# A change to a kernel

A Trainium2 kernel in raw Bass. Each change is traced through the code before it is run; then its result is given, and at the end why.

## The inputs

From the reference program:

~~~python
kernel_name = 'mk_macaron_d1_jaxref_r8_828cc2'
~~~

The reference program's inputs, by name, type and shape:

~~~text
L0_attn_x: float32 [2, 1024, 128]
L0_attn_W_q: float32 [128, 128]
L0_attn_W_k: float32 [128, 128]
L0_attn_W_v: float32 [128, 128]
L0_attn_W_o: float32 [128, 128]
L0_ffn_w_gate: float32 [352, 128]
L0_ffn_w_up: float32 [352, 128]
L0_ffn_w_down: float32 [128, 352]
~~~

## The kernel

This version passes the check below. Parts that the changes do not touch are left out, as marked.

~~~python
from contextlib import ExitStack
import numpy as np
import concourse.bass as bass
from concourse import mybir
ALU = mybir.AluOpType
ACT = mybir.ActivationFunctionType
AX = mybir.AxisListType
F32 = mybir.dt.float32
BF16 = mybir.dt.bfloat16
U32 = mybir.dt.uint32
I32 = mybir.dt.int32
P = 128
B, L, D = 2, 1024, 128
NT = L // P
H, DH = 16, 8
F = 352
QB = 16
G = 4
NG = H // G
FP = 88
FJ = 2 * F // FP
FK = [128, 128, F - 256]
QT = 4
QC = QT * P
SLOTS = 2
NS = 2
KR = 9 * DH
HR = 3 * DH
RT = H * HR // P
KS = KR + 3
VG = G * DH
VB = NG * NT * VG
EPS = 1e-5
SM_SCALE = 1.0 / float(np.sqrt(DH))
NORM_LIMIT = 28.0 * 2.0 / SM_SCALE
PRED = float(np.float32(1.0 - 2.0 ** -24))
EXP_BITS = 0x7F800000
HALF_BIT = 0x00400000
class Chain:
    def __init__(self, engine, sem):
        self.engine, self.sem, self.before, self.n = engine, sem, 0, 0
        engine.sem_clear(sem)
    def wait(self, lane=0):
        if self.n:
            self.engine.wait_ge(self.sem, self.before + lane + 1)
    def step(self, lanes, op):
        for k, lane in enumerate(lanes):
            self.wait(k)
            op(lane).then_inc(self.sem, 1)
        self.before, self.n = self.n, self.n + len(lanes)
def program(nc, x, wgu, wd, wqkv, wo, rope, ident, ident16, ones16, out):
    ctx = ExitStack()
    with ctx:
        def sb(name, shape, dt=F32):
            return ctx.enter_context(nc.sbuf_tensor(name, shape, dt))
        def sem(name):
            return ctx.enter_context(nc.semaphore(name))
        parts_dram = nc.dram_tensor("parts_dram", [2, B * H * HR, L], BF16, kind="Internal").ap()
        shift_dram = nc.dram_tensor("shift_dram", [3, B * H, L], BF16, kind="Internal").ap()
        X = sb("X", [P, (B * NT + 3) * D])
        wgu_sb = sb("wgu_sb", [FP, FJ * D])
        wd_sb = sb("wd_sb", [P, F])
# ... lines 63 to 71 left out
        wt0 = sb("wt0", [P, FJ * D])
        wt1 = sb("wt1", [P, FJ * D])
        wscale = sb("wscale", [P, 2, 64])
# ... lines 75 to 78 left out
        xn = sb("xn", [P, NS, D])
# ... lines 80 to 101 left out
        V = sb("V", [P, B * VB])
# ... lines 103 to 108 left out
        A = sb("A", [P, B * NT * D])
# ... lines 110 to 114 left out
        ps = [ctx.enter_context(nc.psum_tensor(f"ps{i}", [P, 2, 512], F32)) for i in range(4)]
        x_loaded, w_loaded, const_loaded = sem("x_loaded"), sem("w_loaded"), sem("const_loaded")
        w_chain, wq_ready, wT_psum, wT_copied = sem("w_chain"), sem("wq_ready"), sem("wT_psum"), sem("wT_copied")
        consts_set = sem("consts_set")
        a_chain, b_chain, c_chain, d_chain = sem("a_chain"), sem("b_chain"), sem("c_chain"), sem("d_chain")
        xn_ready = sem("xn_ready")
        moments_ready, rstd_chain, rstd_ready = sem("moments_ready"), sem("rstd_chain"), sem("rstd_ready")
        xq_ready, xqT_psum, xqT_ready, g_ready = sem("xq_ready"), sem("xqT_psum"), sem("xqT_ready"), sem("g_ready")
        u_ready, gu_used = sem("u_ready"), sem("gu_used")
        th_ready, hq_ready, hT_psum, hT_ready, y_ready = sem("th_ready"), sem("hq_ready"), sem("hT_psum"), sem("hT_ready"), sem("y_ready")
        x_updated = sem("x_updated")
        moments2_ready, rstd2_ready = sem("moments2_ready"), sem("rstd2_ready")
        xn2_ready, xn2T_psum, xn2T_ready, qkv_ready = sem("xn2_ready"), sem("xn2T_psum"), sem("xn2T_ready"), sem("qkv_ready")
        qk_ready, v_copied, split_chain, parts_ready = sem("qk_ready"), sem("v_copied"), sem("split_chain"), sem("parts_ready")
# ... lines 129 to 136 left out
        norm_max_ready, norm_maxT_psum, norm_top_ready = sem("norm_max_ready"), sem("norm_maxT_psum"), sem("norm_top_ready")
        choice_ready = sem("choice_ready")
        head_loaded = [sem(f"head_loaded{b}") for b in range(B)]
        head_scores = [sem(f"head_scores{b}") for b in range(B)]
        head_maxima = [sem(f"head_maxima{b}") for b in range(B)]
        head_split, head_stored = [sem(f"head_split{b}") for b in range(B)], [sem(f"head_stored{b}") for b in range(B)]
        head_chain = sem("head_chain")
        block = ctx.enter_context(nc.Block())
        def tile(at):
            return bass.ds(at * D, D)
        def copy_on(engine, out, in_):
            return engine.copy(out, in_) if engine is nc.scalar else engine.tensor_copy(out, in_)
        def quantise(v, chain, lanes):
            def blocks(t):
                return t.rearrange("p (b k) -> p b k", k=QB)
            def wide(a):
                return a.unsqueeze(2).to_broadcast([a.shape[0], a.shape[1], QB])
            chain.step(lanes, lambda a: v.tensor_reduce(a[2], blocks(a[0]), AX.X, ALU.max, apply_absolute_value=True))
            chain.step(lanes, lambda a: v.tensor_scalar(a[2], a[2], 1.0 / 6.0, a[6], ALU.mult, ALU.max))
            chain.step(lanes, lambda a: v.reciprocal(a[3], a[2]))
            chain.step(lanes, lambda a: v.tensor_tensor(blocks(a[4]), blocks(a[0]), wide(a[3]), ALU.mult))
            chain.step(lanes, lambda a: v.tensor_scalar(a[5].bitcast(U32), a[4].bitcast(U32), EXP_BITS, HALF_BIT,
                                                        ALU.bitwise_and, ALU.bitwise_or))
            chain.step(lanes, lambda a: v.tensor_scalar(a[5], a[5], 1.5, 2.0 ** 22, ALU.max, ALU.mult))
            chain.step(lanes, lambda a: v.scalar_tensor_tensor(out=a[4], in0=a[4], scalar=PRED, in1=a[5],
                                                               op0=ALU.mult, op1=ALU.add))
            chain.step(lanes, lambda a: v.tensor_tensor(a[4], a[4], a[5], ALU.subtract))
            for k, a in enumerate(lanes):
                chain.wait(k)
                v.tensor_tensor(blocks(a[1]), blocks(a[4]), wide(a[2]), ALU.mult).then_inc(a[7], 1)
        def a_stats(v, at, s):
            c = Chain(v, a_chain)
            c.step([0], lambda _: v.bn_stats(stats[:, s, :], X[:, tile(at)]))
            c.wait()
            v.bn_aggr(moments[:, s, :], stats[:, s, :]).then_inc(moments_ready, 1)
        def a_lane(s):
            return (xn[:, s, :], xn[:, s, :], bscale_a[:, s, 0, :], bscale_a[:, s, 1, :], xn[:, s, :], magic_a[:, s, :],
                    1e-12, xq_ready)
        def b_lane(s):
            n = F // QB
            return (th[:, s, :], hq[:, s, :], bscale[:, s, 0, 0:n], bscale[:, s, 1, 0:n], th[:, s, :], magic[:, s, :],
                    2e-12, hq_ready)
        def a_normalise(v, at, f, s):
            v.wait_ge(rstd_ready, f + 1)
            v.tensor_scalar(xn[:, s, :], X[:, tile(at)], moments[:, s, 0:1], rstd[:, s, 1:2],
                            ALU.subtract, ALU.mult).then_inc(xn_ready, 1)
        def a_quantise(v, at, f, s):
            c = Chain(v, a_chain)
            a_normalise(v, at, f, s)
            v.wait_ge(xn_ready, f + 1)
            quantise(v, c, [a_lane(s)])
        def pool_rstd(g, f, s, m, r, stats_ready, chain, ready):
            g.wait_ge(stats_ready, f + 1)
            g.tensor_tensor(r[:, s, 0:1], m[:, s, 1:2], eps[:, :], ALU.add).then_inc(chain, 1)
            g.wait_ge(chain, f + 1)
            g.tensor_tensor(r[:, s, 1:2], r[:, s, 0:1], minus_half[:, :], ALU.pow).then_inc(ready, 1)
        def a_transpose(pe, f, s, bank):
            pe.wait_ge(xq_ready, f + 1)
            pe.transpose(bank[:, 0:P], xn[:, s, :], id32[:, :]).then_inc(xqT_psum, 1)
        def a_copy(e, f, s, bank):
            e.wait_ge(xqT_psum, f + 1)
            copy_on(e, xT[:, s, :], bank[:, 0:P]).then_inc(xqT_ready, 1)
        def a_gate(pe, f, s, bank):
            pe.wait_ge(xqT_ready, f + 1)
            pe.matmul(bank[:, 0:F], xT[:, s, :], wguT[:, 0:F], start=True, stop=True).then_inc(g_ready, 1)
        def a_up(pe, f, s, bank):
            pe.matmul(bank[:, 0:F], xT[:, s, :], wguT[:, F:2 * F], start=True, stop=True).then_inc(u_ready, 1)
        def b_tanh(a, f, s, bank):
            a.wait_ge(g_ready, f + 1)
            a.activation(th[:, s, :], bank[:, 0:F], ACT.Tanh, scale=0.5).then_inc(th_ready, 1)
        def b_products(v, c, f, s, banks):
            v.wait_ge(th_ready, f + 1)
            c.step([0], lambda _: v.scalar_tensor_tensor(out=th[:, s, :], in0=th[:, s, :], scalar=1.0,
                                                         in1=banks[:, 0, 0:F], op0=ALU.add, op1=ALU.mult))
            v.wait_ge(u_ready, f + 1)
            c.wait()
            v.tensor_tensor(th[:, s, :], th[:, s, :], banks[:, 1, 0:F], ALU.mult).then_inc(gu_used, 1)
        def b_hidden(v, f, s, banks):
            b_products(v, Chain(v, b_chain), f, s, banks)
            c = Chain(v, a_chain)
            v.wait_ge(gu_used, f + 1)
            quantise(v, c, [b_lane(s)])
        def b_hidden_a_quantise(v, f, s, banks, at2, f2, s2, between=None):
            b_products(v, Chain(v, b_chain), f, s, banks)
            a_normalise(v, at2, f2, s2)
            if between:
                between()
            c = Chain(v, a_chain)
            v.wait_ge(gu_used, f + 1)
            v.wait_ge(xn_ready, f2 + 1)
            quantise(v, c, [b_lane(s), a_lane(s2)])
        def b_transpose(pe, f, s, bank):
            pe.wait_ge(hq_ready, f + 1)
            for k, kk in enumerate(FK):
                last = pe.transpose(bank[0:kk, k * P:(k + 1) * P], hq[:, s, k * P:k * P + kk], id32[:, :])
            last.then_inc(hT_psum, 1)
        def b_copy(e, f, s, bank):
            e.wait_ge(hT_psum, f + 1)
            copy_on(e, hT[:, s, 0:2, :], bank[:, 0:2 * P].rearrange("p (k n) -> p k n", k=2)).then_inc(hT_ready, 1)
            copy_on(e, hT[0:FK[2], s, 2, :], bank[0:FK[2], 2 * P:3 * P]).then_inc(hT_ready, 1)
        def b_down(pe, f, s, bank):
            pe.wait_ge(hT_ready, 2 * f + 2)
            for k, kk in enumerate(FK):
                last = pe.matmul(bank[:, 0:D], hT[0:kk, s, k, :], wdT[0:kk, k, :], start=(k == 0), stop=(k == 2))
            last.then_inc(y_ready, 1)
        def b_residual(v, at, f, bank):
            v.wait_ge(y_ready, f + 1)
            return v.scalar_tensor_tensor(out=X[:, tile(at)], in0=bank[:, 0:D], scalar=0.25, in1=X[:, tile(at)],
                                          op0=ALU.mult, op1=ALU.add)
        def c_normalise(v, at, f, s, bank):
            c = Chain(v, c_chain)
            c.step([0], lambda _: b_residual(v, at, f, bank))
            c.step([0], lambda _: v.bn_stats(stats2[:, s, :], X[:, tile(at)]))
            c.wait()
            v.bn_aggr(moments2[:, s, :], stats2[:, s, :]).then_inc(moments2_ready, 1)
        def c_apply(v, at, f, s):
            v.wait_ge(rstd2_ready, f + 1)
            v.tensor_scalar(xn2[:, s, :], X[:, tile(at)], moments2[:, s, 0:1], rstd2[:, s, 1:2],
                            ALU.subtract, ALU.mult).then_inc(xn2_ready, 1)
        def c_transpose(pe, f, s, bank):
            pe.wait_ge(xn2_ready, f + 1)
            pe.transpose(bank[:, 0:P], xn2[:, s, :], id32[:, :]).then_inc(xn2T_psum, 1)
        def c_copy(e, f, s, bank):
            e.wait_ge(xn2T_psum, f + 1)
            copy_on(e, xT2[:, s, :], bank[:, 0:P]).then_inc(xn2T_ready, 1)
        def c_project(pe, f, s, bank):
            pe.wait_ge(xn2T_ready, f + 1)
            pe.matmul(bank[:, 0:3 * D], xT2[:, s, :], wqkv_sb[:, :], start=True, stop=True).then_inc(qkv_ready, 1)
        def d_rope(v, b, t, f, s, bank):
            c = Chain(v, d_chain)
            v.wait_ge(qkv_ready, f + 1)
            half = DH // 2
            qk = bank[:, 0:2 * D].rearrange("p (h r d) -> p h r d", r=2, d=half)
            sin_part = qk_sin[:, s, :].rearrange("p (h r d) -> p h r d", r=2, d=half)
            def table(k, n):
                return rope_sb[:, bass.ds(t * 16 + k * half, n)].unsqueeze(1).to_broadcast([P, 2 * H, n])
            v.tensor_tensor(sin_part[:, :, 0, :], qk[:, :, 1, :], table(3, half), ALU.mult).then_inc(d_chain, 1)
            v.tensor_tensor(sin_part[:, :, 1, :], qk[:, :, 0, :], table(2, half), ALU.mult).then_inc(d_chain, 1)
            v.tensor_tensor(qk_cos[:, s, :].rearrange("p (h d) -> p h d", d=DH),
                            bank[:, 0:2 * D].rearrange("p (h d) -> p h d", d=DH), table(0, DH),
                            ALU.mult).then_inc(d_chain, 1)
            dst = V[:, bass.ds(b * VB, VB)].rearrange("p (g c) -> p g c", g=NG)[:, :, bass.ds(t * VG, VG)]
            v.tensor_copy(dst, bank[:, 2 * D:3 * D].rearrange("p (g c) -> p g c", g=NG)).then_inc(v_copied, 1)
            v.wait_ge(d_chain, 3)
            v.tensor_tensor(qk_cos[:, s, :], qk_cos[:, s, :], qk_sin[:, s, :], ALU.add).then_inc(qk_ready, 1)
        def d_norms(v, i, f, s):
            v.wait_ge(squares_ready, f + 1)
            v.tensor_reduce(norms[:, bass.ds(i, 1), :].rearrange("p a h -> p (a h)"),
                            qk_sin[:, s, :].rearrange("p (h d) -> p h d", d=DH), AX.X, ALU.add).then_inc(norms_ready, 1)
        def d_squares(g, f, s):
            g.wait_ge(qk_ready, f + 1)
            g.tensor_tensor(qk_sin[:, s, :], qk_cos[:, s, :], qk_cos[:, s, :], ALU.mult).then_inc(squares_ready, 1)
        def d_split(g, i, f, s, between=None):
            def part(k):
                return parts[:, s, :, k, :]
            def wide(t):
                return t[:, s, :].rearrange("p (h d) -> p h d", d=DH)
            c = Chain(g, split_chain)
            c.step([0], lambda _: g.tensor_copy(part(0), wide(qk_cos)))
            if between:
                between()
            c.step([0], lambda _: g.tensor_tensor(wide(rest), wide(qk_cos), part(0), ALU.subtract))
            c.step([0], lambda _: g.tensor_copy(part(1), wide(rest)))
            c.step([0], lambda _: g.tensor_tensor(wide(rest), wide(rest), part(1), ALU.subtract))
            c.wait()
            g.tensor_copy(part(2), wide(rest)).then_inc(parts_ready, 1)
            g.wait_ge(norms_ready, f + 1)
            g.tensor_tensor(shift16[:, s, :], norms[:, bass.ds(i, 1), 0:H].rearrange("p a h -> p (a h)"),
                            minus_half[:, 0:1].to_broadcast([P, H]), ALU.mult).then_inc(parts_ready, 1)
        def d_transpose(pe, f, s, bank):
            pe.wait_ge(parts_ready, 2 * f + 2)
            dst = bank.bitcast(BF16)
            rows = parts[:, s, :, :, :].rearrange("p h k d -> p (h k d)")
            for k in range(2 * RT):
                pe.transpose(dst[:, k * P:(k + 1) * P], rows[:, k * P:(k + 1) * P], id16[:, :])
            pe.transpose(dst[0:H, 2 * RT * P:(2 * RT + 1) * P], shift16[:, s, :], id16[:, :]).then_inc(partsT_psum, 1)
        def d_copy(a, i, f, bank):
            a.wait_ge(partsT_psum, f + 1)
            src = bank.bitcast(BF16)
            a.copy(partsT[:, bass.ds(i, 1), :, :].rearrange("p o k n -> p (o k) n"),
                   src[:, 0:2 * RT * P].rearrange("p (k n) -> p k n", n=P)).then_inc(partsT_ready, 1)
            a.copy(shiftT[:, bass.ds(i, 1), :].rearrange("p o n -> p (o n)"),
                   src[0:H, 2 * RT * P:(2 * RT + 1) * P]).then_inc(partsT_ready, 1)
        def d_store(sp, b, t, i):
            sp.wait_ge(partsT_ready, 2 * i + 2)
            cols = bass.ds(t * P, P)
            src = partsT[:, bass.ds(i, 1), :, :].rearrange("p o k n -> p (o k) n")
            for qk in range(2):
                dst = parts_dram[qk, bass.ds(b * (H * HR), H * HR), cols].rearrange("(k p) n -> p k n", p=P)
                sp.dma_start(dst, src[:, qk * RT:(qk + 1) * RT, :]).then_inc(parts_stored, 16)
            dst = shift_dram[0, bass.ds(b * H, H), cols]
            sp.dma_start(dst, shiftT[:, bass.ds(i, 1), :].rearrange("p o n -> p (o n)")).then_inc(parts_stored, 16)
        def w_stage(g, i, s):
            g.tensor_copy(A_stage[:, s, :], A[:, tile(i)]).then_inc(staged, 1)
        def w_transpose(pe, i, s, bank):
            pe.wait_ge(staged, i + 1)
            pe.transpose(bank[:, 0:P], A_stage[:, s, :], id32[:, :]).then_inc(aT_psum, 1)
        def w_copy(a, i, s, bank):
            a.wait_ge(aT_psum, i + 1)
            a.copy(xT2[:, s, :], bank[:, 0:P]).then_inc(aT_ready, 1)
        def w_project(pe, i, s, bank):
            pe.wait_ge(aT_ready, i + 1)
            pe.matmul(bank[:, 0:D], xT2[:, s, :], wo_sb[:, :], start=True, stop=True).then_inc(ao_ready, 1)
        def w_residual(v, at, i, s, bank):
            c = Chain(v, a_chain)
            v.wait_ge(ao_ready, i + 1)
            c.step([0], lambda _: v.tensor_tensor(X[:, tile(at)], X[:, tile(at)], bank[:, 0:D], ALU.add))
            c.step([0], lambda _: v.bn_stats(stats[:, s, :], X[:, tile(at)]))
            c.wait()
            v.bn_aggr(moments[:, s, :], stats[:, s, :]).then_inc(moments_ready, 1)
        def over_tiles(engine, step, first, last):
            for t in range(first, 2):
                step(t, t % 2)
            with engine.Fori(0, last // 2 - 1) as r:
                for k in range(2):
                    step(r * 2 + (2 + k), k)
        LAST_F = B * NT + NT + 2
        ATTN_FREE = 2
        UNITS = 2 * NG
        PER_LOOP = 4
        misc = ps[3]
        @block.sync
        def _(sp):
# ... lines 360 to 362 left out
            sp.dma_start(wgu_sb[:, :].rearrange("p (j k) -> p j k", j=FJ),
                         wgu.rearrange("(j p) k -> p j k", p=FP)).then_inc(w_loaded, 16)
            sp.dma_start(wd_sb[:, :], wd).then_inc(w_loaded, 16)
            sp.wait_ge(zeros_ready, 1)
            for k in range(1, 3):
# ... lines 368 to 372 left out
            def load_group(n, par):
                def rows(qk, r0, count):
                    view = parts_dram[qk, bass.ds(n * (G * HR), G * HR), :]
                    return view.rearrange("(h r) n -> r h n", r=HR)[r0:r0 + count]
                for j in range(3):
                    sp.dma_start(Kop[par][j * HR:(j + 1) * HR, :, :], rows(1, 0, HR)).then_inc(ops_loaded[par], 16)
                    for i in range(3):
                        r0 = j * HR + i * DH
                        sp.dma_start(Qop[par][r0:r0 + DH, :, :], rows(0, j * DH, DH)).then_inc(ops_loaded[par], 16)
                sp.dma_start(Qop[par][KR:KS, :, :], shift_dram[:, bass.ds(n * G, G), :]).then_inc(ops_loaded[par], 16)
# ... lines 383 to 436 left out
        def _(g):
            g.memset(zeros16[:, :], 0.0).then_inc(zeros_ready, 1)
            g.memset(minus_half[:, :], -0.5).then_inc(consts_set, 1)
            g.memset(eps[:, :], EPS).then_inc(consts_set, 1)
            g.memset(X[:, 0:D], 0.0).then_inc(consts_set, 1)
            g.memset(X[:, (B * NT + 1) * D:(B * NT + 3) * D], 0.0).then_inc(consts_set, 1)
            for par in range(2):
                g.memset(Vop[par][:, :, :, :], 1.0).then_inc(consts_set, 1)
            g.wait_ge(consts_set, 6)
            def rstd_1(f, s):
                pool_rstd(g, f, s, moments, rstd, moments_ready, rstd_chain, rstd_ready)
            def rstd_2(f, s):
                pool_rstd(g, f, s, moments2, rstd2, moments2_ready, rstd2_chain, rstd2_ready)
            rstd_1(0, 0)
            rstd_1(1, 1)
            rstd_1(2, 0)
            rstd_2(0, 0)
            rstd_1(3, 1)
            def tile_step(t, k):
                d_squares(g, t - 2, k)
                d_split(g, t - 2, t - 2, k, between=lambda: (rstd_2(t - 1, 1 - k), rstd_1(t + 2, k)))
            over_tiles(g, tile_step, 2, NT)
            for t in range(NT - 2, NT):
                d_squares(g, t, t % 2)
                d_split(g, t, t, t % 2, between=lambda: rstd_2(t + 1, (t + 1) % 2))
            def group_v(n, par):
                g.wait_ge(pv_done, n * (2 * NT) + SLOTS)
                src = V[:, bass.ds(n * (NT * VG), NT * VG)].rearrange("p (t h d) -> p t h d", t=NT, h=G)
                g.tensor_copy(Vop[par][:, :, :, 0:DH], src).then_inc(vop_ready, 1)
            g.wait_ge(v_copied, NT)
            with g.Fori(0, 2) as m:
                for k in range(PER_LOOP):
                    if k % 2 == 0:
                        group_v(m * 2 + k // 2, k // 2)
                    U = m * PER_LOOP + k
                    d_squares(g, U + NT, k % 2)
                    rstd_1(U + (NT + 2), k % 2)
                    d_split(g, U + NT, U + NT, k % 2)
                    rstd_2(U + (NT + 1), (k + 1) % 2)
            g.wait_ge(v_copied, B * NT)
            g.wait_ge(attn_ready, ATTN_FREE + UNITS)
            with g.Fori(0, 2) as m:
                for k in range(PER_LOOP):
                    if k % 2 == 0:
                        group_v(m * 2 + (NG + k // 2), k // 2)
                    U = m * PER_LOOP + k
                    w_stage(g, U, k % 2)
                    rstd_1(U + (B * NT + 2), k % 2)
            g.wait_ge(attn_ready, ATTN_FREE + 2 * UNITS)
            for j in range(3):
                w_stage(g, NT + j, j % 2)
                rstd_1(LAST_F + j, j % 2)
            def last_step(t, k):
                w_stage(g, t + (NT + 3), (k + 1) % 2)
                rstd_1(t + (LAST_F + 3), (k + 1) % 2)
            over_tiles(g, last_step, 0, NT - 4)
            last_step(NT - 4, 0)
        @block.vector
        def _(v):
            wc = Chain(v, w_chain)
            v.wait_ge(w_loaded, 32)
            quantise(v, wc, [(wgu_sb[:, :], wgu_sb[:, :], wscale[0:FP, 0, :], wscale[0:FP, 1, :], wt0[0:FP, :],
                              wt1[0:FP, :], 1e-12, wq_ready)])
            v.wait_ge(wq_ready, 1)
            wc = Chain(v, w_chain)
            quantise(v, wc, [(wd_sb[:, :], wd_sb[:, :], wscale[:, 0, 0:F // QB], wscale[:, 1, 0:F // QB],
                              wt0[:, 0:F], wt1[:, 0:F], 1e-12, wq_ready)])
            v.wait_ge(x_loaded, 16 * B)
            v.wait_ge(const_loaded, 16 * 5)
            for t in range(2):
                a_stats(v, 1 + t, t)
            for t in range(2):
                a_normalise(v, 1 + t, t, t)
            c = Chain(v, a_chain)
            v.wait_ge(xn_ready, 2)
            quantise(v, c, [a_lane(0), a_lane(1)])
            def tile_step(t, k, first=False):
                a_stats(v, t + 3, k)
                b_hidden_a_quantise(v, t, k, ps[k], t + 3, t + 2, k,
                                    between=None if first else lambda: c_apply(v, t, t - 1, 1 - k))
                if not first:
                    d_rope(v, 0, t - 1, t - 1, 1 - k, ps[2 + (1 - k)][:, 1, :])
                c_normalise(v, t + 1, t, k, ps[k][:, 1, :])
                if not first:
                    d_norms(v, t - 1, t - 1, 1 - k)
            tile_step(0, 0, first=True)
            over_tiles(v, tile_step, 1, NT)
            b_products(v, Chain(v, b_chain), NT, 0, ps[0])
            c_apply(v, NT, NT - 1, 1)
            c = Chain(v, a_chain)
            v.wait_ge(gu_used, NT + 1)
            quantise(v, c, [b_lane(0)])
            d_rope(v, 0, NT - 1, NT - 1, 1, ps[3][:, 1, :])
            d_norms(v, NT - 1, NT - 1, 1)
            c_normalise(v, NT + 1, NT, 0, ps[0][:, 1, :])
            def choose_shift(b):
                v.wait_ge(norms_ready, (b + 1) * NT)
                v.tensor_reduce(norm_max[:, b:b + 1], norms[:, b * NT:(b + 1) * NT, :], AX.XY,
                                ALU.max).then_inc(norm_max_ready, 1)
                v.wait_ge(norm_maxT_psum, b + 1)
                v.tensor_reduce(norm_top[:, b:b + 1], misc[0:1, 1, 0:P], AX.X, ALU.max).then_inc(norm_top_ready, 1)
                v.wait_ge(norm_top_ready, b + 1)
                v.tensor_scalar(by_maximum[:, b:b + 1], norm_top[:, b:b + 1], NORM_LIMIT, None,
                                ALU.is_gt).then_inc(choice_ready, 1)
                v.wait_ge(choice_ready, b + 1)
                with v.If(v.value_load(by_maximum[0:1, b:b + 1]) > 0):
                    with v.Fori(0, H) as h:
                        for t in range(NT):
                            v.wait_ge(head_scores[b], h * NT + (t + 1))
                            v.tensor_reduce(row_max[:, t:t + 1], ps[t % 2][:, :, :], AX.XY,
                                            ALU.max).then_inc(head_maxima[b], 1)
                        c = Chain(v, head_chain)
                        v.wait_ge(head_maxima[b], h * NT + NT)
                        c.step([0], lambda _: v.tensor_scalar(row_max[:, :], row_max[:, :], -1.0, None, ALU.mult))
                        for k in range(2):
                            c.step([0], lambda _: v.tensor_copy(row_max16[:, k, :], row_max[:, :]))
                            c.step([0], lambda _: v.tensor_tensor(row_max[:, :], row_max[:, :], row_max16[:, k, :],
                                                                  ALU.subtract))
                        c.wait()
                        v.tensor_copy(row_max16[:, 2, :], row_max[:, :]).then_inc(head_split[b], 1)
            choose_shift(0)
            def copy_o(u, qc):
                v.wait_ge(pv_done, u * NT + (SLOTS + NT))
                v.tensor_copy(Osb[:, qc, :], ps[2][:, qc, :]).then_inc(o_copied, 1)
            def divide(b, t0, grp, u, qc):
                v.wait_ge(oT_psum, u + 1)
                o = ps[2][:, qc, :].rearrange("p (t h c) -> p t h c", t=QT, h=G)
                rd = rden[:, qc, :].rearrange("p (t h o) -> p t h o", t=QT, o=1)
                v.reciprocal(rd, o[:, :, :, DH:DH + 1]).then_inc(o_chain, 1)
                v.wait_ge(o_chain, u + 1)
                dst = A[:, bass.ds(b * (NT * D) + qc * (QT * D), QT * D)].rearrange("p (t c) -> p t c", t=QT)
                dst = dst[:, :, bass.ds(grp * VG, VG)].rearrange("p t (h d) -> p t h d", h=G)
                v.tensor_tensor(dst, o[:, :, :, 0:DH], rd.to_broadcast([P, QT, G, DH]),
                                ALU.mult).then_inc(attn_ready, 1)
            with v.Fori(0, 2) as m:
                for k in range(PER_LOOP):
                    U = m * PER_LOOP + k
                    c_apply(v, U + (NT + 1), U + NT, k % 2)
                    if k:
                        copy_o(U - 1, (k - 1) % 2)
                    c_copy(v, U + NT, k % 2, misc[:, 1, :])
                    a_copy(v, U + (NT + 1), (k + 1) % 2, misc[:, 0, :])
                    d_rope(v, 1, U, U + NT, k % 2, misc[:, 1, :])
                    a_stats(v, U + (NT + 3), k % 2)
                    d_norms(v, U + NT, U + NT, k % 2)
                    b_hidden_a_quantise(v, U + (NT + 1), (k + 1) % 2, misc, U + (NT + 3), U + (NT + 2), k % 2)
                    if k:
                        divide(0, 0, m * 2 + (k - 1) // 2, U - 1, (k - 1) % 2)
                    b_copy(v, U + (NT + 1), (k + 1) % 2, misc[:, 0, :])
                    c_normalise(v, U + (NT + 2), U + (NT + 1), (k + 1) % 2, misc[:, 1, :])
                copy_o(m * PER_LOOP + (PER_LOOP - 1), 1)
                divide(0, 0, m * 2 + 1, m * PER_LOOP + (PER_LOOP - 1), 1)
            choose_shift(1)
            a_copy(v, B * NT + 1, 1, misc[:, 0, :])
            with v.Fori(0, 2) as m:
                for k in range(PER_LOOP):
                    U = m * PER_LOOP + k
                    u = U + UNITS
                    if k:
                        copy_o(u - 1, (k - 1) % 2)
                    b_hidden(v, U + (B * NT + 1), (k + 1) % 2, misc)
                    w_residual(v, U + 1, U, k % 2, misc[:, 1, :])
                    if k:
                        divide(1, 0, m * 2 + (k - 1) // 2, u - 1, (k - 1) % 2)
                    a_quantise(v, U + 1, U + (B * NT + 2), k % 2)
                    a_copy(v, U + (B * NT + 2), k % 2, misc[:, 0, :])
                    b_residual(v, U, U + (B * NT + 1), misc[:, 1, :]).then_inc(x_updated, 1)
                copy_o(m * PER_LOOP + (UNITS + PER_LOOP - 1), 1)
                divide(1, 0, m * 2 + 1, m * PER_LOOP + (UNITS + PER_LOOP - 1), 1)
            b_hidden(v, LAST_F - 1, 1, misc)
            w_residual(v, NT + 1, NT, 0, ps[2][:, 1, :])
            b_residual(v, NT, LAST_F - 1, misc[:, 1, :]).then_inc(x_updated, 1)
            w_residual(v, NT + 2, NT + 1, 1, ps[3][:, 1, :])
            for t in range(2):
                a_normalise(v, NT + 1 + t, LAST_F + t, t)
            c = Chain(v, a_chain)
            v.wait_ge(xn_ready, LAST_F + 2)
            quantise(v, c, [a_lane(0), a_lane(1)])
            def residual(t, k):
                b_residual(v, t + (NT + 1), t + LAST_F, ps[k][:, 1, :]).then_inc(x_updated, 1)
            def last_step(t, k, first=False):
                w_residual(v, t + (NT + 3), t + (NT + 2), k, ps[2 + k][:, 1, :])
                if not first:
                    residual(t - 1, 1 - k)
                b_hidden_a_quantise(v, t + LAST_F, k, ps[k], t + (NT + 3), t + (LAST_F + 2), k)
            last_step(0, 0, first=True)
            over_tiles(v, last_step, 1, NT - 2)
            for t in range(NT - 2, NT):
                residual(t - 1, (t - 1) % 2)
                b_hidden(v, t + LAST_F, t % 2, ps[t % 2])
            residual(NT - 1, 1)
        @block.scalar
        def _(a):
            a.dma_start(id32[:, :], ident).then_inc(const_loaded, 16)
            a.dma_start(wqkv_sb[:, :], wqkv).then_inc(const_loaded, 16)
            a.dma_start(rope_sb[:, :], rope).then_inc(const_loaded, 16)
            a.dma_start(id16[:, :], ident16).then_inc(const_loaded, 16)
            a.dma_start(wo_sb[:, :], wo).then_inc(const_loaded, 16)
            a.wait_ge(wT_psum, 1)
            for h in range(2):
                a.copy(wguT[:, h * F:(h + 1) * F], ps[0][:, h, 0:F]).then_inc(wT_copied, 1)
            a.wait_ge(wT_psum, 2)
            a.copy(wdT[:, 0:2, :], ps[1][:, 0, 0:2 * P].rearrange("p (k n) -> p k n", k=2)).then_inc(wT_copied, 1)
            a.copy(wdT[0:FK[2], 2, :], ps[1][0:FK[2], 0, 2 * P:3 * P]).then_inc(wT_copied, 1)
            a_copy(a, 0, 0, ps[0][:, 0, :])
            b_tanh(a, 0, 0, ps[0][:, 0, :])
            def tile_step(t, k, first=0):
                if first < 2:
                    c_copy(a, t - 1, 1 - k, ps[2 + (1 - k)][:, 0, :])
                a_copy(a, t + 1, 1 - k, ps[1 - k][:, 0, :])
                b_tanh(a, t + 1, 1 - k, ps[1 - k][:, 0, :])
                if not first:
                    d_copy(a, t - 2, t - 2, ps[2 + k][:, 0, :])
                b_copy(a, t, k, ps[k][:, 0, :])
            tile_step(0, 0, first=2)
            tile_step(1, 1, first=1)
            over_tiles(a, tile_step, 2, NT)
            c_copy(a, NT - 1, 1, ps[3][:, 0, :])
            d_copy(a, NT - 2, NT - 2, ps[2][:, 0, :])
            b_copy(a, NT, 0, ps[0][:, 0, :])
            d_copy(a, NT - 1, NT - 1, ps[3][:, 0, :])
            def exps(n0, k, st, pr):
                kk = (k % 2) * NT + st
                a.wait_ge(scores_ready, n0 * (4 * NT) + (k * 2 * NT + 2 * st + pr + 1))
                if pr == 0:
                    a.wait_ge(pv_done, n0 * (2 * NT) + (k * NT + st + 1))
                a.activation(prob[:, kk % SLOTS, 2 * pr:2 * pr + 2, :], ps[pr][:, :, :], ACT.Exp,
                             scale=SM_SCALE).then_inc(probs_ready, 1)
            a.sem_inc(probs_ready, 2)
            with a.Fori(0, 2) as m:
                for k in range(PER_LOOP):
                    U = m * PER_LOOP + k
                    for st in range(NT):
                        exps(m * 2, k, st, 0)
                        if st == 3:
                            b_tanh(a, U + (NT + 1), (k + 1) % 2, misc[:, 0, :])
                        if st == 5:
                            d_copy(a, U + NT, U + NT, misc[:, 1, :])
                        exps(m * 2, k, st, 1)
            with a.Fori(0, 2) as m:
                for k in range(PER_LOOP):
                    U = m * PER_LOOP + k
# ... lines 679 to 688 left out
            w_copy(a, NT, 0, ps[2][:, 0, :])
            b_copy(a, LAST_F - 1, 1, misc[:, 0, :])
            w_copy(a, NT + 1, 1, ps[3][:, 0, :])
            a_copy(a, LAST_F, 0, ps[0][:, 0, :])
            b_tanh(a, LAST_F, 0, ps[0][:, 0, :])
            w_copy(a, NT + 2, 0, ps[2][:, 0, :])
            def last_step(t, k):
                a_copy(a, t + (LAST_F + 1), 1 - k, ps[1 - k][:, 0, :])
                b_tanh(a, t + (LAST_F + 1), 1 - k, ps[1 - k][:, 0, :])
                w_copy(a, t + (NT + 3), 1 - k, ps[2 + (1 - k)][:, 0, :])
                b_copy(a, t + LAST_F, k, ps[k][:, 0, :])
            over_tiles(a, last_step, 0, NT - 4)
            last_step(NT - 4, 0)
            for t in range(NT - 3, NT):
                if t < NT - 1:
                    a_copy(a, t + (LAST_F + 1), (t + 1) % 2, ps[(t + 1) % 2][:, 0, :])
                    b_tanh(a, t + (LAST_F + 1), (t + 1) % 2, ps[(t + 1) % 2][:, 0, :])
                b_copy(a, t + LAST_F, t % 2, ps[t % 2][:, 0, :])
        @block.tensor
        def _(pe):
            pe.wait_ge(const_loaded, 16 * 5)
            pe.wait_ge(wq_ready, 1)
            for j in range(FJ):
                last = pe.transpose(ps[0][:, j // 4, (j % 4) * FP:(j % 4 + 1) * FP], wgu_sb[:, j * D:(j + 1) * D],
                                    id32[0:FP, 0:FP])
            last.then_inc(wT_psum, 1)
            pe.wait_ge(wq_ready, 2)
            for k, kk in enumerate(FK):
                last = pe.transpose(ps[1][0:kk, 0, k * P:(k + 1) * P], wd_sb[:, k * P:k * P + kk], id32[:, :])
            last.then_inc(wT_psum, 1)
            pe.wait_ge(wT_copied, 4)
            a_transpose(pe, 0, 0, ps[0][:, 0, :])
            a_gate(pe, 0, 0, ps[0][:, 0, :])
            a_up(pe, 0, 0, ps[0][:, 1, :])
            def tile_step(t, k, first=0):
                ab, ab1, cd, cd1 = ps[k], ps[1 - k], ps[2 + k], ps[2 + (1 - k)]
                if first < 2:
                    c_transpose(pe, t - 1, 1 - k, cd1[:, 0, :])
                a_transpose(pe, t + 1, 1 - k, ab1[:, 0, :])
                if first < 2:
                    c_project(pe, t - 1, 1 - k, cd1[:, 1, :])
                a_gate(pe, t + 1, 1 - k, ab1[:, 0, :])
                if first < 2:
                    pe.wait_ge(moments2_ready, t)
                a_up(pe, t + 1, 1 - k, ab1[:, 1, :])
                if not first:
                    d_transpose(pe, t - 2, k, cd[:, 0, :])
                    pe.wait_ge(partsT_ready, 2 * t - 2)
                    pe.wait_ge(v_copied, t - 1)
                b_transpose(pe, t, k, ab[:, 0, :])
                b_down(pe, t, k, ab[:, 1, :])
            tile_step(0, 0, first=2)
            tile_step(1, 1, first=1)
            over_tiles(pe, tile_step, 2, NT)
            c_transpose(pe, NT - 1, 1, ps[3][:, 0, :])
            c_project(pe, NT - 1, 1, ps[3][:, 1, :])
            d_transpose(pe, NT - 2, 0, ps[2][:, 0, :])
# ... lines 746 to 750 left out
            def choose_shift(b):
                pe.wait_ge(norm_max_ready, b + 1)
                pe.transpose(misc[0:1, 1, 0:P], norm_max[:, b:b + 1], id32[:, :]).then_inc(norm_maxT_psum, 1)
                pe.wait_ge(choice_ready, b + 1)
                with pe.If(pe.value_load(by_maximum[0:1, b:b + 1]) > 0):
                    with pe.Fori(0, H) as h:
                        pe.wait_ge(head_loaded[b], h * (16 * 12) + 16 * 12)
                        for t in range(NT):
                            if t >= 2:
                                pe.wait_ge(head_maxima[b], h * NT + (t - 1))
                            for q in range(2):
                                last = pe.matmul(ps[t % 2][:, q, :], Qop[0][0:KR, 0, t * P:(t + 1) * P],
                                                 Kop[0][0:KR, 0, q * QC:(q + 1) * QC], start=True, stop=True)
                            last.then_inc(head_scores[b], 1)
                    pe.wait_ge(head_maxima[b], H * NT)
            def scores(n0, k, st, pr):
                pe.wait_ge(probs_ready, n0 * (4 * NT) + (k * 2 * NT + 2 * st + pr + 1))
                for q in range(2):
                    j = 2 * pr + q
                    last = pe.matmul(ps[pr][:, q, :], Kop[k // 2][:, j, st * P:(st + 1) * P],
                                     Qop[k // 2][:, j, (k % 2) * QC:(k % 2 + 1) * QC], start=True, stop=True)
                last.then_inc(scores_ready, 1)
            def values(n0, k, st):
                kk = (k % 2) * NT + st
                pe.wait_ge(probs_ready, n0 * (4 * NT) + (k * 2 * NT + 2 * st + 4))
                if st == 0:
                    if k % 2 == 0:
                        pe.wait_ge(vop_ready, n0 + (k // 2 + 1))
                    pe.wait_ge(attn_ready, n0 * 2 + (k + ATTN_FREE - 1))
                for j in range(G):
                    last = pe.matmul(ps[2][32 * j:32 * j + 32, k % 2, :], Vop[k // 2][:, st, j, :],
                                     prob[:, kk % SLOTS, j, :], start=(st == 0), stop=(st == NT - 1))
                last.then_inc(pv_done, 1)
            def turn(u, qc):
                pe.wait_ge(o_copied, u + 1)
                for k in range(QT):
                    last = pe.transpose(ps[2][:, qc, k * P:(k + 1) * P], Osb[:, qc, k * P:(k + 1) * P], id32[:, :])
                last.then_inc(oT_psum, 1)
            def attend(b, m, beside):
                n0 = m * 2 + b * NG
# ... lines 791 to 804 left out
                turn(n0 * 2 + (PER_LOOP - 1), 1)
            pe.wait_ge(moments2_ready, NT + 1)
            choose_shift(0)
            pe.sem_inc(pv_done, SLOTS)
            pe.sem_inc(attn_ready, ATTN_FREE)
            with pe.Fori(0, 2) as m:
                def before(k, st):
# ... lines 812 to 824 left out
                    if st == 4:
                        pe.wait_ge(gu_used, f + 1)
                        d_transpose(pe, c, sc, b1)
                    if st == 6:
# ... lines 829 to 833 left out
            f = B * NT + 1
            pe.wait_ge(moments2_ready, f)
            choose_shift(1)
            a_transpose(pe, f, 1, misc[:, 0, :])
            a_gate(pe, f, 1, misc[:, 0, :])
            a_up(pe, f, 1, misc[:, 1, :])
            with pe.Fori(0, 2) as m:
                def after(k, st):
# ... lines 842 to 844 left out
                    if st == 1:
                        pe.wait_ge(gu_used, f + 1)
                        w_transpose(pe, i, si, b1)
                    if st == 3:
# ... lines 849 to 872 left out
            w_project(pe, NT + 2, 0, ps[2][:, 1, :])
            def gate_up(t, k, first=False):
                a_transpose(pe, t + LAST_F, k, ps[k][:, 0, :])
                a_gate(pe, t + LAST_F, k, ps[k][:, 0, :])
                if not first:
                    pe.wait_ge(x_updated, t + NT)
                a_up(pe, t + LAST_F, k, ps[k][:, 1, :])
            def down(t, k):
                b_transpose(pe, t + LAST_F, k, ps[k][:, 0, :])
                b_down(pe, t + LAST_F, k, ps[k][:, 1, :])
            def last_step(t, k):
                gate_up(t + 1, 1 - k)
                w_transpose(pe, t + (NT + 3), 1 - k, ps[2 + (1 - k)][:, 0, :])
                w_project(pe, t + (NT + 3), 1 - k, ps[2 + (1 - k)][:, 1, :])
                down(t, k)
# ... lines 888 to 893 left out
def kernel(L0_attn_x, L0_attn_W_q, L0_attn_W_k, L0_attn_W_v, L0_attn_W_o, L0_ffn_w_gate, L0_ffn_w_up, L0_ffn_w_down):
# ... lines 895 to 916 left out
    args = [nc.dram_tensor(k, a.shape, mybir.dt.from_np(a.dtype), kind="ExternalInput").ap() for k, a in arrays.items()]
    out = nc.dram_tensor("out", (B, L, D), F32, kind="ExternalOutput").ap()
# ... lines 919 to 922 left out
~~~

## The check

Each version is built for the chip and then run in the instruction-level simulator with its race detector on. The run must end, and the outputs must be finite and agree with the reference within bounds. A version can fail by a data race, a semaphore race, a deadlock, NaN or inf, wrong values, a read of memory that it has not written, or a refusal by the build. The simulator fills memory that was never written with NaN and refuses most reads of bytes that still belong to an earlier tile.

## Change 1, to the kernel above

~~~diff
--- before.py
+++ after.py
@@ -146,7 +146,7 @@
             return bass.ds(at * D, D)
         def copy_on(engine, out, in_):
             return engine.copy(out, in_) if engine is nc.scalar else engine.tensor_copy(out, in_)
-        def quantise(v, chain, lanes):
+        def quantise(v, chain, lanes, between=None):
             def blocks(t):
                 return t.rearrange("p (b k) -> p b k", k=QB)
             def wide(a):
@@ -154,6 +154,8 @@
             chain.step(lanes, lambda a: v.tensor_reduce(a[2], blocks(a[0]), AX.X, ALU.max, apply_absolute_value=True))
             chain.step(lanes, lambda a: v.tensor_scalar(a[2], a[2], 1.0 / 6.0, a[6], ALU.mult, ALU.max))
             chain.step(lanes, lambda a: v.reciprocal(a[3], a[2]))
+            if between:
+                between()
             chain.step(lanes, lambda a: v.tensor_tensor(blocks(a[4]), blocks(a[0]), wide(a[3]), ALU.mult))
             chain.step(lanes, lambda a: v.tensor_scalar(a[5].bitcast(U32), a[4].bitcast(U32), EXP_BITS, HALF_BIT,
                                                         ALU.bitwise_and, ALU.bitwise_or))
@@ -211,20 +213,18 @@
             v.wait_ge(u_ready, f + 1)
             c.wait()
             v.tensor_tensor(th[:, s, :], th[:, s, :], banks[:, 1, 0:F], ALU.mult).then_inc(gu_used, 1)
+        def b_quantise(v, f, s, between=None):
+            c = Chain(v, a_chain)
+            v.wait_ge(gu_used, f + 1)
+            quantise(v, c, [b_lane(s)], between)
         def b_hidden(v, f, s, banks):
             b_products(v, Chain(v, b_chain), f, s, banks)
-            c = Chain(v, a_chain)
-            v.wait_ge(gu_used, f + 1)
-            quantise(v, c, [b_lane(s)])
-        def b_hidden_a_quantise(v, f, s, banks, at2, f2, s2, between=None):
-            b_products(v, Chain(v, b_chain), f, s, banks)
-            a_normalise(v, at2, f2, s2)
-            if between:
-                between()
+            b_quantise(v, f, s)
+        def ab_quantise(v, f, s, f2, s2, between=None):
             c = Chain(v, a_chain)
             v.wait_ge(gu_used, f + 1)
             v.wait_ge(xn_ready, f2 + 1)
-            quantise(v, c, [b_lane(s), a_lane(s2)])
+            quantise(v, c, [b_lane(s), a_lane(s2)], between)
         def b_transpose(pe, f, s, bank):
             pe.wait_ge(hq_ready, f + 1)
             for k, kk in enumerate(FK):
@@ -447,18 +447,20 @@
                 pool_rstd(g, f, s, moments, rstd, moments_ready, rstd_chain, rstd_ready)
             def rstd_2(f, s):
                 pool_rstd(g, f, s, moments2, rstd2, moments2_ready, rstd2_chain, rstd2_ready)
-            rstd_1(0, 0)
-            rstd_1(1, 1)
-            rstd_1(2, 0)
+            for t in range(4):
+                rstd_1(t, t % 2)
             rstd_2(0, 0)
-            rstd_1(3, 1)
-            def tile_step(t, k):
-                d_squares(g, t - 2, k)
-                d_split(g, t - 2, t - 2, k, between=lambda: (rstd_2(t - 1, 1 - k), rstd_1(t + 2, k)))
-            over_tiles(g, tile_step, 2, NT)
-            for t in range(NT - 2, NT):
-                d_squares(g, t, t % 2)
-                d_split(g, t, t, t % 2, between=lambda: rstd_2(t + 1, (t + 1) % 2))
+            def tile_step(t, k, last=False):
+                def between():
+                    if not last:
+                        rstd_1(t + 3, 1 - k)
+                    rstd_2(t, k)
+                d_squares(g, t - 1, 1 - k)
+                d_split(g, t - 1, t - 1, 1 - k, between)
+            over_tiles(g, tile_step, 1, NT - 2)
+            tile_step(NT - 2, 0)
+            for t in range(NT - 1, NT + 1):
+                tile_step(t, t % 2, last=True)
             def group_v(n, par):
                 g.wait_ge(pv_done, n * (2 * NT) + SLOTS)
                 src = V[:, bass.ds(n * (NT * VG), NT * VG)].rearrange("p (t h d) -> p t h d", t=NT, h=G)
@@ -493,16 +495,7 @@
             last_step(NT - 4, 0)
         @block.vector
         def _(v):
-            wc = Chain(v, w_chain)
-            v.wait_ge(w_loaded, 32)
-            quantise(v, wc, [(wgu_sb[:, :], wgu_sb[:, :], wscale[0:FP, 0, :], wscale[0:FP, 1, :], wt0[0:FP, :],
-                              wt1[0:FP, :], 1e-12, wq_ready)])
-            v.wait_ge(wq_ready, 1)
-            wc = Chain(v, w_chain)
-            quantise(v, wc, [(wd_sb[:, :], wd_sb[:, :], wscale[:, 0, 0:F // QB], wscale[:, 1, 0:F // QB],
-                              wt0[:, 0:F], wt1[:, 0:F], 1e-12, wq_ready)])
             v.wait_ge(x_loaded, 16 * B)
-            v.wait_ge(const_loaded, 16 * 5)
             for t in range(2):
                 a_stats(v, 1 + t, t)
             for t in range(2):
@@ -510,22 +503,34 @@
             c = Chain(v, a_chain)
             v.wait_ge(xn_ready, 2)
             quantise(v, c, [a_lane(0), a_lane(1)])
-            def tile_step(t, k, first=False):
-                a_stats(v, t + 3, k)
-                b_hidden_a_quantise(v, t, k, ps[k], t + 3, t + 2, k,
-                                    between=None if first else lambda: c_apply(v, t, t - 1, 1 - k))
+            a_stats(v, 3, 0)
+            v.wait_ge(w_loaded, 32)
+            quantise(v, Chain(v, w_chain), [(wgu_sb[:, :], wgu_sb[:, :], wscale[0:FP, 0, :], wscale[0:FP, 1, :],
+                                             wt0[0:FP, :], wt1[0:FP, :], 1e-12, wq_ready)])
+            c = Chain(v, w_chain)
+            v.wait_ge(wq_ready, 1)
+            quantise(v, c, [(wd_sb[:, :], wd_sb[:, :], wscale[:, 0, 0:F // QB], wscale[:, 1, 0:F // QB],
+                             wt0[:, 0:F], wt1[:, 0:F], 1e-12, wq_ready)])
+            a_normalise(v, 3, 2, 0)
+            b_products(v, Chain(v, b_chain), 0, 0, ps[0])
+            v.wait_ge(const_loaded, 16 * 5)
+            def tile_step(t, k, first=False, last=False):
+                ab_quantise(v, t, k, t + 2, k, between=None if first else lambda: c_apply(v, t, t - 1, 1 - k))
                 if not first:
                     d_rope(v, 0, t - 1, t - 1, 1 - k, ps[2 + (1 - k)][:, 1, :])
+                if not last:
+                    a_stats(v, t + 4, 1 - k)
+                b_products(v, Chain(v, b_chain), t + 1, 1 - k, ps[1 - k])
                 c_normalise(v, t + 1, t, k, ps[k][:, 1, :])
+                if not last:
+                    a_normalise(v, t + 4, t + 3, 1 - k)
                 if not first:
                     d_norms(v, t - 1, t - 1, 1 - k)
             tile_step(0, 0, first=True)
-            over_tiles(v, tile_step, 1, NT)
-            b_products(v, Chain(v, b_chain), NT, 0, ps[0])
-            c_apply(v, NT, NT - 1, 1)
-            c = Chain(v, a_chain)
-            v.wait_ge(gu_used, NT + 1)
-            quantise(v, c, [b_lane(0)])
+            over_tiles(v, tile_step, 1, NT - 2)
+            tile_step(NT - 2, 0)
+            tile_step(NT - 1, 1, last=True)
+            b_quantise(v, NT, 0, between=lambda: c_apply(v, NT, NT - 1, 1))
             d_rope(v, 0, NT - 1, NT - 1, 1, ps[3][:, 1, :])
             d_norms(v, NT - 1, NT - 1, 1)
             c_normalise(v, NT + 1, NT, 0, ps[0][:, 1, :])
@@ -579,7 +584,9 @@
                     d_rope(v, 1, U, U + NT, k % 2, misc[:, 1, :])
                     a_stats(v, U + (NT + 3), k % 2)
                     d_norms(v, U + NT, U + NT, k % 2)
-                    b_hidden_a_quantise(v, U + (NT + 1), (k + 1) % 2, misc, U + (NT + 3), U + (NT + 2), k % 2)
+                    a_normalise(v, U + (NT + 3), U + (NT + 2), k % 2)
+                    b_products(v, Chain(v, b_chain), U + (NT + 1), (k + 1) % 2, misc)
+                    ab_quantise(v, U + (NT + 1), (k + 1) % 2, U + (NT + 2), k % 2)
                     if k:
                         divide(0, 0, m * 2 + (k - 1) // 2, U - 1, (k - 1) % 2)
                     b_copy(v, U + (NT + 1), (k + 1) % 2, misc[:, 0, :])
@@ -612,19 +619,24 @@
             c = Chain(v, a_chain)
             v.wait_ge(xn_ready, LAST_F + 2)
             quantise(v, c, [a_lane(0), a_lane(1)])
-            def residual(t, k):
+            w_residual(v, NT + 3, NT + 2, 0, ps[2][:, 1, :])
+            b_products(v, Chain(v, b_chain), LAST_F, 0, ps[0])
+            a_normalise(v, NT + 3, LAST_F + 2, 0)
+            def last_step(t, k, ahead=3):
+                if ahead >= 2:
+                    ab_quantise(v, t + LAST_F, k, t + (LAST_F + 2), k)
+                else:
+                    b_quantise(v, t + LAST_F, k)
+                if ahead >= 3:
+                    w_residual(v, t + (NT + 4), t + (NT + 3), 1 - k, ps[2 + (1 - k)][:, 1, :])
+                if ahead >= 1:
+                    b_products(v, Chain(v, b_chain), t + (LAST_F + 1), 1 - k, ps[1 - k])
                 b_residual(v, t + (NT + 1), t + LAST_F, ps[k][:, 1, :]).then_inc(x_updated, 1)
-            def last_step(t, k, first=False):
-                w_residual(v, t + (NT + 3), t + (NT + 2), k, ps[2 + k][:, 1, :])
-                if not first:
-                    residual(t - 1, 1 - k)
-                b_hidden_a_quantise(v, t + LAST_F, k, ps[k], t + (NT + 3), t + (LAST_F + 2), k)
-            last_step(0, 0, first=True)
-            over_tiles(v, last_step, 1, NT - 2)
-            for t in range(NT - 2, NT):
-                residual(t - 1, (t - 1) % 2)
-                b_hidden(v, t + LAST_F, t % 2, ps[t % 2])
-            residual(NT - 1, 1)
+                if ahead >= 3:
+                    a_normalise(v, t + (NT + 4), t + (LAST_F + 3), 1 - k)
+            over_tiles(v, last_step, 0, NT - 4)
+            for t in range(NT - 4, NT):
+                last_step(t, t % 2, ahead=NT - 1 - t)
         @block.scalar
         def _(a):
             a.dma_start(id32[:, :], ident).then_inc(const_loaded, 16)
@@ -641,9 +653,9 @@
             a_copy(a, 0, 0, ps[0][:, 0, :])
             b_tanh(a, 0, 0, ps[0][:, 0, :])
             def tile_step(t, k, first=0):
+                a_copy(a, t + 1, 1 - k, ps[1 - k][:, 0, :])
                 if first < 2:
                     c_copy(a, t - 1, 1 - k, ps[2 + (1 - k)][:, 0, :])
-                a_copy(a, t + 1, 1 - k, ps[1 - k][:, 0, :])
                 b_tanh(a, t + 1, 1 - k, ps[1 - k][:, 0, :])
                 if not first:
                     d_copy(a, t - 2, t - 2, ps[2 + k][:, 0, :])
@@ -722,15 +734,14 @@
             a_up(pe, 0, 0, ps[0][:, 1, :])
             def tile_step(t, k, first=0):
                 ab, ab1, cd, cd1 = ps[k], ps[1 - k], ps[2 + k], ps[2 + (1 - k)]
+                a_transpose(pe, t + 1, 1 - k, ab1[:, 0, :])
+                a_gate(pe, t + 1, 1 - k, ab1[:, 0, :])
                 if first < 2:
                     c_transpose(pe, t - 1, 1 - k, cd1[:, 0, :])
-                a_transpose(pe, t + 1, 1 - k, ab1[:, 0, :])
+                    pe.wait_ge(moments2_ready, t)
+                a_up(pe, t + 1, 1 - k, ab1[:, 1, :])
                 if first < 2:
                     c_project(pe, t - 1, 1 - k, cd1[:, 1, :])
-                a_gate(pe, t + 1, 1 - k, ab1[:, 0, :])
-                if first < 2:
-                    pe.wait_ge(moments2_ready, t)
-                a_up(pe, t + 1, 1 - k, ab1[:, 1, :])
                 if not first:
                     d_transpose(pe, t - 2, k, cd[:, 0, :])
                     pe.wait_ge(partsT_ready, 2 * t - 2)
~~~

### Trace

1. The diff in order.
 - `quantise` takes `between`, called after the reciprocal.
 - `b_hidden_a_quantise` is split: `b_products` and `a_normalise` move to the callers, leaving `b_quantise` and `ab_quantise` (`a_chain`, `gu_used`, `xn_ready`).
 - GPSIMD: four `rstd_1` calls, then `rstd_2(0, 0)`; `tile_step` re-indexed to `d_squares(t - 1)`, `rstd_1(t + 3)`, `rstd_2(t)`.
 - Vector prologue: the `x` quantisation goes first, then `a_stats(v, 3, 0)`, weight quantisation, `a_normalise(v, 3, 2, 0)`, `b_products(0)`.
 - Vector `tile_step`: software-pipelined, with `b_products(t+1)` and `a_stats(t + 4)` inside step t.
 - Attention loop: `a_normalise` now stands before `b_products`.
 - Last phase: same pipelining with an `ahead` count.
 - Scalar: `a_copy` before `c_copy`.
 - PE: `a_transpose` and `a_gate` before `c_transpose`; `a_up` before `c_project`.

2. `quantise` with `between`. Does the callback disturb the chain? `c_apply` waits `rstd2_ready`, writes `xn2` and increments `xn2_ready`; it touches neither `a_chain` nor a lane operand. The next `chain.step` waits on counts from the reciprocal only. It closes.

3. `Chain` clears a semaphore when built. Are all earlier increments in? In `quantise` the last chained step is the subtract, and `chain.wait(k)` for the final multiply demands `before + k + 1`, which for the last lane is every increment. In `a_stats` the `c.wait()` covers the one increment. For `w_chain`, `c = Chain(v, w_chain)` precedes `v.wait_ge(wq_ready, 1)`, but the first weight chain had already been awaited by its last multiply. The second chain overwrites `wt0` and `wscale` after `wq_ready` reaches 1, so the reads are finished. No semaphore fault.

4. GPSIMD counts. `over_tiles(g, tile_step, 1, NT - 2)` with NT = 8 gives t = 1, then `Fori(0, 2)` gives 2..5; then t = 6, 7, 8, the last two with `last=True`. `rstd_1` runs f = 0..3, then t+3 = 4..9; the following loop starts at NT+2 = 10. `rstd_2` runs 0, then 1..8; the loop starts at NT+1 = 9. `d_squares` covers 0..7. Each counter is contiguous.

5. Vector counts. Steps t = 0..7: `a_stats` has f = t+3 = 3..9 for t = 0..6, after the explicit f = 0, 1, 2. `b_products` covers 0 and then 1..8. `c_normalise` gives 0..7, then NT. The attention loop continues at `a_stats` f = 10. Counts agree.

6. Does the new order deadlock? Take t = 3. `c_apply` f = 2 waits for `rstd2_ready` 3, from GPSIMD step 2, which needs `d_rope(1)` and `c_normalise(2)` in vector step 2. `b_products(4)` needs `u_ready` 5; PE's `a_up(4)` waits `moments2_ready` 3, from vector step 2, and first `c_transpose(2)`, whose `xn2_ready` 3 comes from the `c_apply` inside this step's `ab_quantise`. `a_normalise` f = 6 waits `rstd_ready` 7; GPSIMD step 3 issues it after `d_squares(2)`, met by `d_rope(2)` earlier in vector step 3. No cycle appears.

7. First prologue hazard: `a_stats(v, 3, 0)` overwrites `stats[:, 0]` and `moments[:, 0]`. Are f = 0's readers done? `v.wait_ge(xn_ready, 2)` stands before it, so `a_normalise` f = 0 has finished, and `rstd_ready` 1 had to precede that. GPSIMD's rewrite of `rstd[:, 0]` for f = 2 needs `moments_ready` 3, later still. Closed.

8. Second prologue hazard: `a_normalise(v, 3, 2, 0)` writes `xn[:, 0, :]`. `xn` is `[P, NS, D]` with NS = 2, so f = 0 and f = 2 share slot 0. `a_lane(0)` left f = 0's quantised tile there. Its consumer is `pe.transpose(bank[:, 0:P], xn[:, s, :], id32[:, :])` in `a_transpose(pe, 0, 0, ...)`. Has PE read it before vector overwrites it?
 - Vector's waits between the quantisation and the overwrite are `moments`-side chain waits, `w_loaded` 32, the `w_chain` values, `wq_ready` 1, and `rstd_ready` 3. `rstd_ready` comes from GPSIMD, which waits only on `moments_ready` 3 and `rstd_chain`. None depends on PE.
 - PE reaches `a_transpose(pe, 0, 0, ...)` only after `wq_ready` 2, the wd transposes, and `pe.wait_ge(wT_copied, 4)`, which needs Scalar's copies. `wq_ready` 2 is incremented by the very vector instruction in front of `a_normalise`.
 - The statement that would have closed it is `b_products` for f = 0: its `th_ready` 1 follows `g_ready`, `xqT_ready`, `xqT_psum` 1, hence PE's read. Before the change it stood ahead of `a_normalise`; now it stands behind it.
 The write and the read are unordered. PE must pass two transposing stages and four copies while vector has only one instruction to issue, so the overwrite is also very likely to land first. The Trainium skill's overview page states that engines run independently and that unsynchronised access to the same memory is a hazard.

9. Do the other moved `a_normalise` calls share the fault? In `tile_step`, f = t+3 in slot 1-k follows `b_products(t+1)`, whose `th_ready` t+2 implies that f = t+1 was transposed. In the attention loop at U = 0, f = 10 overwrites f = 8; `b_products(8)` ended before that loop, and later trips have it from the previous trip. In the last phase `a_normalise(v, NT + 3, LAST_F + 2, 0)` follows `b_products(LAST_F)`, and in `last_step` it follows `b_products` too. Only the prologue is exposed.

10. PE and PSUM reorder. `a_transpose(t+1)` writes `ps[1-k][:, 0]`; `b_copy(t-1)` finished because `b_down(t-1)` waited `hT_ready`. `a_up(t+1)` writes bank 1 after `moments2_ready` t, past the residual read. `c_transpose` reuses `ps[2+(1-k)]` after the previous trip's `partsT_ready` and `v_copied` waits. These hold.

11. Moved constants. `const_loaded` is now awaited before the first `d_rope`, the first vector reader of `rope_sb`; the earlier vector work uses none of those five tensors. `a_lane(0)` and the weight quantisation use separate scratch.

12. Weighing. The fault of step 8 sits at the start of the run on every schedule: no wait orders the vector write of `xn[:, 0, :]` for f = 2 with PE's read for f = 0. Wrong values for the first tile would follow, but the race detector should meet the unordered pair first. The forecast is a data race in SBUF.

Verdict before the run: it fails with a data race (chance of passing: 3 in 100).

### Result

The version failed with a data race.

~~~text
RaceCondition: Single-core race (core 0)
READ(xn) without proper synchronization with prior op WRITE(xn) which is DVE instruction #45, but this READ is only synchronized with DVE instructions through #44.
Prior Instruction I-1310 : DVE TensorScalarPtr wait:S[rstd_ready]>=3 out=[dt.float32@xn_set:[[256, 128], [1, 128]]] in=[dt.float32@X_set+384:[[2432, 128], [1, 128]], dt.float32@moments_set:[[4, 128], [1, 1]], dt.float32@rstd_set+1:[[4, 128], [1, 1]]] op0=AluOpType.subtract reverse0=False op1=AluOpType.mult reverse1=False apply_transpose=False is_tensor_scalar_addr=False is_scalar_tensor_tensor=False is_tensor_tensor_scan=False negate_second_output=False  update:S[xn_ready]++1
Current Instruction I-4457 :  PE Matmult wait:S[xq_ready]>=1 out=[dt.float32@ps0_set:[[1024, 128], [1, 128]]] in=[dt.float32@id32_set:[[128, 128], [1, 128]], dt.float32@xn_set:[[256, 128], [1, 128]]] start_tensor_calc=True stop_tensor_calc=True is_transpose=True tile_size=(128, 128) tile_position=(0, 0)  update:S[xqT_psum]++1
~~~

## Trying a fix

Step 8 found this fault: DVE instruction #45, I-1310, with its `rstd_ready` wait for 3, is `a_normalise(v, 3, 2, 0)`; PE's I-4457, waiting for `xq_ready` 1, is `a_transpose(pe, 0, 0, ...)`. The overwrite must stand behind `b_products` for f = 0, whose `th_ready` wait proves that read.

~~~diff
--- before.py
+++ after.py
@@ -512,6 +512,6 @@
             quantise(v, c, [(wd_sb[:, :], wd_sb[:, :], wscale[:, 0, 0:F // QB], wscale[:, 1, 0:F // QB],
                              wt0[:, 0:F], wt1[:, 0:F], 1e-12, wq_ready)])
+            b_products(v, Chain(v, b_chain), 0, 0, ps[0])
             a_normalise(v, 3, 2, 0)
-            b_products(v, Chain(v, b_chain), 0, 0, ps[0])
             v.wait_ge(const_loaded, 16 * 5)
             def tile_step(t, k, first=False, last=False):
~~~

The wait for `th_ready` 1 follows `g_ready`, `xqT_ready` and `xqT_psum`, so PE has read slot 0 of `xn` before the overwrite. No count or buffer changes. `b_products` for f = 0 needs both weight quantisations, which still precede it, and nothing it waits for needs f = 2 normalised. The remaining risk is a second fault in the pipelined loops, which the early stop hid; their slot reuse and waits, recounted, appear ordered. Chance of passing: 90 in 100.

The patched version passed the check.

The run confirms that the swapped order passes the whole check, and the check found no second fault behind the first; the patched version was not run on a chip. The patch cures the fault and gives up only the normalising of f = 2 ahead of the `b_products` wait. "must stand behind `b_products`" is too strong: a wait for `xqT_psum` 1 before the overwrite would order it too. Step 9's other places need no mending.

## Why change 1 failed

The rule, from the code: a slot of a reused buffer whose old contents were last read on another engine may be rewritten only after that last reader is known to have finished. Before the change the `th_ready` wait in `b_products` gave that proof, as a side effect of the call order. A chip is exposed too: the engines share no order without a semaphore, and a late PE read would take f = 2's unquantised rows for f = 0 (not run).

The trace in hindsight. Step 8 reached the cause, and the run of the patched version bears it out. Steps 4 and 5, recounted, hold: `rstd_1` 0..9, `rstd_2` 0..8, `d_squares` 0..7, `a_stats` 3..9 after the first three, `b_products` 0..8.

One sentence of step 8 overstates: PE need not pass "two transposing stages and four copies" while vector has one instruction left. The wgu transposes wait only for `const_loaded` and `wq_ready` 1, so they and their two copies can finish while vector still quantises wd. Behind `wq_ready` 2 stand the wd transposes and the last two copies. The conclusion does not rest on that count.

Steps 3, 6 and 9 decide the rest: the semaphore clears, the absence of a cycle and the other moved calls. The patched version keeps all of these and passed, which agrees with them in the simulator.

To carry over. When a pipelining change moves the write of a reused buffer slot ahead of another call, check whether that call's wait was the only proof that the slot's previous reader on another engine had finished, and check the prologue separately from the loop.
